# A change to a kernel

A Trainium2 kernel in raw Bass. Each change is traced through the code before it is run; then its result is given, and at the end why.

## The inputs

From the reference program:

~~~python
kernel_name = 'mk_metaformer_d2_conv_nhwc768_r4_8c67d3'
~~~

The reference program's inputs, by name, type and shape:

~~~text
x: float32 [1, 16, 16, 192]
L0_conv_w_qkv: float32 [192, 576]
L0_conv_b_qkv: float32 [576]
L0_conv_w_o: float32 [192, 192]
L0_conv_b_o: float32 [192]
L0_conv_rel_pos_h: float32 [31, 16]
L0_conv_rel_pos_w: float32 [31, 16]
L0_ffn_router_W: float32 [8, 192]
L0_ffn_gate_W_0: float32 [432, 192]
L0_ffn_gate_W_1: float32 [528, 192]
L0_ffn_gate_W_2: float32 [624, 192]
L0_ffn_gate_W_3: float32 [752, 192]
L0_ffn_gate_W_4: float32 [896, 192]
L0_ffn_gate_W_5: float32 [1088, 192]
L0_ffn_gate_W_6: float32 [1312, 192]
L0_ffn_gate_W_7: float32 [1584, 192]
L0_ffn_up_W_0: float32 [432, 192]
L0_ffn_up_W_1: float32 [528, 192]
L0_ffn_up_W_2: float32 [624, 192]
L0_ffn_up_W_3: float32 [752, 192]
L0_ffn_up_W_4: float32 [896, 192]
L0_ffn_up_W_5: float32 [1088, 192]
L0_ffn_up_W_6: float32 [1312, 192]
L0_ffn_up_W_7: float32 [1584, 192]
L0_ffn_down_W_0: float32 [192, 432]
L0_ffn_down_W_1: float32 [192, 528]
L0_ffn_down_W_2: float32 [192, 624]
L0_ffn_down_W_3: float32 [192, 752]
L0_ffn_down_W_4: float32 [192, 896]
L0_ffn_down_W_5: float32 [192, 1088]
L0_ffn_down_W_6: float32 [192, 1312]
L0_ffn_down_W_7: float32 [192, 1584]
L1_conv_qkv_w: float32 [576, 192]
L1_conv_qkv_b: float32 [576]
L1_conv_proj_w: float32 [192, 192]
L1_conv_proj_b: float32 [192]
L1_ffn_gate_w: float32 [8, 192]
L1_ffn_gate_b: float32 [8]
L1_ffn_w1: float32 [8, 768, 192]
L1_ffn_b1: float32 [8, 768]
L1_ffn_w2: float32 [8, 192, 768]
L1_ffn_b2: float32 [8, 192]
~~~

## The kernel

This version passes the check below. Parts that the changes do not touch are left out, as marked.

~~~python
from contextlib import ExitStack
import concourse.bass as bass
from concourse import mybir
P = 128
F32 = mybir.dt.float32
F32R = mybir.dt.float32r
ALU = mybir.AluOpType
ACT = mybir.ActivationFunctionType
AX_X = mybir.AxisListType.X
TOK = 256
TT = TOK // P
GRID = 16
C = 192
CL = C - P
HEADS = 12
HD = C // HEADS
SLOT = 32
HB = P // SLOT
HG = HEADS // HB
QK = HG * P
SCALE = float(HD) ** -0.5
# ... lines 22 to 28 stand in the diff
E = 8
HID0 = [432, 528, 624, 752, 896, 1088, 1312, 1584]
HID1 = 4 * C
BANK = 512
TILES0 = [-(-h // P) for h in HID0]
SIZE0 = [3 * h + n * C for h, n in zip(HID0, TILES0)]
OFF0 = [sum(SIZE0[:e]) for e in range(E + 1)]
TILES1 = HID1 // P
SIZE1 = HID1 + HID1 // 2 + TILES1 * C
W_QK, W_V, W_OUT, W_ROUTER = 0, 2 * QK, 2 * QK + C, 2 * QK + 2 * C
W_END = W_ROUTER + E
# ... lines 40 to 46 stand in the diff
    with ExitStack() as ctx:
        def sb(name, shape, dtype=F32):
            return ctx.enter_context(nc.sbuf_tensor(name, [P] + shape, dtype))
        def sem(name):
            return ctx.enter_context(nc.semaphore(name))
        w0 = sb("w0", [OFF0[E]])
        att_hi = sb("att_hi", [W_END])
        att_lo = sb("att_lo", [W_END])
        par = sb("par", [2, B_END])
        rel_t = sb("rel_t", [2, REL_W])
        const = sb("const", [CONST_W])
        ident, upper = const[:, 0:P], const[:, P:2 * P]
# ... lines 59 to 65 stand in the diff
        x = sb("x", [TT, C])
        xn = sb("xn", [TT, C + CL])
        xnT = sb("xnT", [2, TOK])
        stats = sb("stats", [TT, 6])
        mean_var = sb("mean_var", [TT, 2])
        var_eps = sb("var_eps", [TT])
        rstd = sb("rstd", [TT])
        parts = sb("parts", [6, HG, TOK], F32R)
        q_round, q_parts, k_hi, k_lo, rel_hi, rel_lo = (parts[:, i] for i in range(6))
        scratch = sb("scratch", [SCRATCH])
        used = [0]
        def carve(n):
            used[0] += n
            return scratch[:, used[0] - n:used[0]]
# ... lines 80 to 86 stand in the diff
        oT = sb("oT", [2, TOK])
        used[0] = 0
        chosen = parts[:].rearrange("p a g t -> p (a g t)")[:, 0:TT * E * SLOTS].rearrange("p (t e s) -> p t e s", t=TT, e=E)
        xn_parts = parts[:].rearrange("p a g t -> p (a g t)")[:, TT * E * SLOTS:TT * E * SLOTS + 2 * TT * (C + CL)]
# ... lines 91 to 104 stand in the diff
        pick = sb("pick", [4, TT, E])
        tmp = sb("tmp", [TT, E])
        red = sb("red", [8, TT])
        combT = oT[:, 0, :]
        bank = [ctx.enter_context(nc.psum_tensor(f"bank{i}", [P, BANK], F32)) for i in range(8)]
        x_landed, const_landed, par_landed, rel_landed = (sem(s) for s in ("x_landed", "const_landed", "par_landed", "rel_landed"))
        att_landed = [sem(f"att_landed{i}") for i in range(2)]
# ... lines 112 to 118 stand in the diff
        q_psum, k_psum, v_psum, rel_psum = sem("q_psum"), sem("k_psum"), sem("v_psum"), sem("rel_psum")
        q_ready, q_rounded, q_split = sem("q_ready"), sem("q_rounded"), sem("q_split")
        k_ready, k_rounded, k_split, v_ready = sem("k_ready"), sem("k_rounded"), sem("k_split"), sem("v_ready")
        rel_half, rel_ready, rel_rounded, rel_split = sem("rel_half"), sem("rel_ready"), sem("rel_rounded"), sem("rel_split")
        scores_psum, max_ready, probs_ready = sem("scores_psum"), sem("max_ready"), sem("probs_ready")
        probsT_psum, probsT_vec, probsT_act = sem("probsT_psum"), sem("probsT_vec"), sem("probsT_act")
        o_copied, o_turned = sem("o_copied"), sem("o_turned")
        o_psum, o_ready, oT_psum, oT_ready = sem("o_psum"), sem("o_ready"), sem("oT_psum"), sem("oT_ready")
        proj_psum, x_ready = sem("proj_psum"), sem("x_ready")
        logit_psum, logit_ready, exp_ready = sem("logit_psum"), sem("logit_ready"), sem("exp_ready")
        gate_ready = sem("gate_ready")
        combT_psum, combT_ready, bias2_psum = sem("combT_psum"), sem("combT_ready"), sem("bias2_psum")
        acc_ready = sem("acc_ready")
        xn_rounded, xn_split = sem("xn_rounded"), sem("xn_split")
        picked, place_psum, place_ready, counts_ready = sem("picked"), sem("place_psum"), sem("place_ready"), sem("counts_ready")
        chosen_ready, weighted_ready = sem("chosen_ready"), sem("weighted_ready")
        xe_psum, xe_act, xe_vec = sem("xe_psum"), sem("xe_act"), sem("xe_vec")
        weightedT_psum, weightedT_act, weightedT_vec = sem("weightedT_psum"), sem("weightedT_act"), sem("weightedT_vec")
        moe_done = sem("moe_done")
        def stream_sems(name):
            return {s: sem(f"{s}_{name}") for s in
                    ("up_psum", "silu_ready", "hidden_vec", "hidden_act", "hidden_used", "y_ready", "combined")}
        main = [stream_sems(f"main{layer}") for layer in range(2)]
        over = [[None] + [stream_sems(f"over{layer}_{i}") for i in range(1, PASSES)] for layer in range(2)]
        over_chosen, over_gathered, over_x = (
# ... lines 144 to 157 stand in the diff
            if hidden_by_act(layer, n):
# ... lines 159 to 168 stand in the diff
            return bank[5 + e % 2]
        def extra_passes(eng, layer, body, skipped):
            eng.wait_ge(counts_ready, layer + 1)
            most = eng.value_load(counts[0:1, E:E + 1], min_val=0, max_val=TOK)
            for i in range(1, PASSES):
                with eng.If(most > i * SLOTS):
                    for e in range(E):
                        n = eng.value_load(counts[0:1, e:e + 1], min_val=0, max_val=TOK)
                        with eng.If(n > i * SLOTS):
                            body(i, e)
                        with eng.Else():
# ... lines 180 to 187 stand in the diff
            if turned_by_act(n):
                eng.wait_ge(probsT_act, (n + 1) // 3)
            else:
                eng.wait_ge(probsT_vec, n + 1 - (n + 1) // 3)
        block = ctx.enter_context(nc.Block())
        @block.sync
        def _(sp):
# ... lines 195 to 197 left out
            sp.dma_start(att_lo[0:CL, :], weights_lo[0]).then_inc(att_landed[0], 16)
            sp.dma_start(par[:], params).then_inc(par_landed, 16)
            sp.dma_start(rel_t[:], rel_in).then_inc(rel_landed, 16)
            sp.dma_start(onehot[:], const_in[:, CONST_W:CONST_W + TOK]).then_inc(rel_landed, 16)
            sp.dma_start(bias1[:], bias1_in).then_inc(bias_landed, 16)
            sp.dma_start(bias2[0:E, :], bias2_in).then_inc(bias_landed, 16)
            for e in range(E):
                sp.dma_start(w0[:, OFF0[e]:OFF0[e + 1]], experts0[:, OFF0[e]:OFF0[e + 1]]).then_inc(e0_landed[e], 16)
            sp.wait_ge(logit_psum, 1)
            sp.dma_start(att_hi[:], weights_hi[1]).then_inc(att_landed[1], 16)
            sp.dma_start(att_lo[0:CL, :], weights_lo[1]).then_inc(att_landed[1], 16)
            sp.wait_ge(moe_done, 1)
            for e in range(E):
                sp.dma_start(w0[:, e * SIZE1:(e + 1) * SIZE1], experts1[:, e]).then_inc(e1_landed[e], 16)
            sp.wait_ge(x_ready, 4)
            sp.dma_start(out.rearrange("(t p) c -> p t c", p=P), x[:]).then_inc(out_landed, 16)
            sp.wait_ge(out_landed, 16)
        @block.gpsimd
        def _(pool):
# ... lines 217 to 222 stand in the diff
            for n in range(4):
                pool.wait_ge(stats_ready, n + 1)
                nc.gpsimd.tensor_scalar(var_eps[:], mean_var[:, :, 1], LN_EPS[n], None, ALU.add).then_inc(pool_step, 1)
                pool.wait_ge(pool_step, n + 1)
                nc.gpsimd.tensor_tensor(rstd[:], var_eps[:], small[:, 0:1].to_broadcast([P, TT]), ALU.pow).then_inc(rstd_ready, 1)
                if n % 2 == 0:
                    layer = n // 2
                    for g in range(HG):
                        pool.wait_ge(k_ready, HG * layer + g + 1)
                        pool.wait_ge(k_rounded, HG * layer + g + 1)
                        nc.gpsimd.tensor_tensor(k_lo[:, g], kT[:, g], k_hi[:, g].bitcast(F32), ALU.subtract).then_inc(k_split, 1)
                    if layer == 0:
                        pool.wait_ge(rel_ready, 2 * HG)
                        for g in range(HG):
                            pool.wait_ge(rel_rounded, g + 1)
                            nc.gpsimd.tensor_tensor(rel_lo[:, g], relT[:, g], rel_hi[:, g].bitcast(F32), ALU.subtract).then_inc(rel_split, 1)
                else:
                    layer = n // 2
                    pool.wait_ge(xn_ready, 2 * TT * (n + 1))
# ... lines 242 to 248 stand in the diff
                    for e in range(E):
                        for t in range(TT):
                            nc.gpsimd.tensor_scalar(weighted[:, t, e, :], places, place[:, t, e:e + 1], gate[:, t, e:e + 1],
                                                    ALU.is_equal, ALU.mult).then_inc(weighted_ready, 1)
        @block.scalar
        def _(act):
            def norm_T(n):
                act.wait_ge(xnT_psum, n + 1)
                nc.scalar.copy(xnT[:, 0, :], bank[6][:, 0:TOK]).then_inc(xnT_act, 1)
            def copy_o(layer, g):
                act.wait_ge(o_psum, layer * HEADS + (g + 1) * HB)
                act.wait_ge(q_split, HG * (layer + 1))
                nc.scalar.copy(qT[:, g, :], bank[6 + g % 2][:, 0:TOK]).then_inc(o_copied, 1)
            def copy_weightedT(layer, pair):
                act.wait_ge(weightedT_psum, 4 * layer + pair + 1)
                nc.scalar.copy(weightedT[0:SLOTS, 2 * pair:2 * pair + 2].rearrange("p e t -> p (e t)"),
# ... lines 265 to 289 stand in the diff
                act.wait_ge(q_psum, layer + 1)
                for g in range(HG):
                    for part, done in ((q_round, q_rounded), (qT, q_ready)):
                        nc.scalar.activation(part[:, g, :], bank[g // 2][:, (g % 2) * TOK:(g % 2 + 1) * TOK], ACT.Identity,
                                             bias=par[:, layer, B_QK + g:B_QK + g + 1]).then_inc(done, 1)
                if layer == 0:
                    act.wait_ge(rel_psum, 1)
                    for half in range(2):
                        rows = relT[:].rearrange("p g (r c) -> p r g c", c=GRID)[:, 8 * half:8 * half + 8]
                        nc.scalar.activation(rows, bank[5 + half][:, 0:HG * P].rearrange("p (r g c) -> p r g c", r=8, g=HG),
                                             ACT.Copy, scale=small[:, 1:2]).then_inc(rel_half, 1)
                for h in range(HEADS + 2):
                    if h < HEADS:
                        head = layer * HEADS + h
# ... lines 304 to 309 stand in the diff
                            nc.scalar.activation(probs[:, h % HB, t, :], bank[h % HB][:, t * TOK:(t + 1) * TOK], ACT.Exp,
                                                 bias=neg_max[:, h, t:t + 1]).then_inc(probs_ready, 1)
                    if h >= 2 and turned_by_act(layer * HEADS + h - 2):
                        head = layer * HEADS + h - 2
                        act.wait_ge(probsT_psum, head + 1)
                        if head >= TRING:
                            act.wait_ge(o_psum, head - TRING + 1)
                        nc.scalar.copy(probsT[:, head % TRING], bank[4 + head % 2][:]).then_inc(probsT_act, 1)
                    if h >= HB + 3 and (h - 3) % HB == 0:
                        copy_o(layer, (h - 3) // HB - 1)
                copy_o(layer, HG - 1)
                act.wait_ge(oT_psum, layer + 1)
                nc.scalar.copy(oT[:, 0, :], bank[7][:, 0:TOK]).then_inc(oT_ready, 1)
                nc.scalar.copy(oT[0:CL, 1, :], bank[7][0:CL, TOK:2 * TOK]).then_inc(oT_ready, 1)
                norm_T(2 * layer + 1)
                act.wait_ge(logit_ready, layer + 1)
                nc.scalar.activation(ex[:], logit[:], ACT.Exp).then_inc(exp_ready, 1)
# ... lines 327 to 338 stand in the diff
            steps = [0]
            def step(ins):
                steps[0] += 1
                ins.then_inc(vec_step, 1)
                dve.wait_ge(vec_step, steps[0])
            def norm(n):
                for t in range(TT):
                    step(nc.vector.bn_stats(stats[:, t, :], x[:, t, :]))
                step(nc.vector.bn_aggr(mean_var[:, 0, :], stats[:, 0, :]))
                nc.vector.bn_aggr(mean_var[:, 1, :], stats[:, 1, :]).then_inc(stats_ready, 1)
                dve.wait_ge(rstd_ready, n + 1)
                for t in range(TT):
                    nc.vector.tensor_scalar(xn[:, t, 0:C], x[:, t, :], mean_var[:, t, 0:1], rstd[:, t:t + 1],
                                            ALU.subtract, ALU.mult).then_inc(xn_ready, 1)
                    nc.vector.tensor_scalar(xn[:, t, C:C + CL], x[:, t, P:C], mean_var[:, t, 0:1], rstd[:, t:t + 1],
                                            ALU.subtract, ALU.mult).then_inc(xn_ready, 1)
                dve.wait_ge(xnT_psum, n + 1)
                nc.vector.tensor_copy(xnT[:, 1, :], bank[7][:, 0:TOK]).then_inc(xnT_vec, 1)
            def attend(layer):
# ... lines 358 to 360 left out
                for g in range(HG):
                    for part, done in ((k_hi, k_rounded), (kT, k_ready)):
                        nc.vector.tensor_scalar(part[:, g, :], bank[2 + g // 2][:, (g % 2) * TOK:(g % 2 + 1) * TOK],
                                                par[:, layer, B_QK + HG + g:B_QK + HG + g + 1], SCALE,
                                                ALU.add, ALU.mult).then_inc(done, 1)
                    dve.wait_ge(q_ready, HG * layer + g + 1)
                    dve.wait_ge(q_rounded, HG * layer + g + 1)
                    nc.vector.scalar_tensor_tensor(q_parts[:, g], q_round[:, g].bitcast(F32), small[:, 3:4], qT[:, g],
                                                   ALU.mult, ALU.add).then_inc(q_split, 1)
                dve.wait_ge(v_psum, layer + 1)
                for t in range(TT):
                    nc.vector.tensor_tensor(v1[:, t, :, 0:HD], bank[4][:, t * C:(t + 1) * C].rearrange("p (h d) -> p h d", d=HD),
                                            par[:, layer, B_V:B_V + C].rearrange("p (h d) -> p h d", d=HD), ALU.add).then_inc(v_ready, 1)
                if layer == 0:
                    dve.wait_ge(rel_psum, 2)
                    dve.wait_ge(rel_half, 2)
                    for half, b in enumerate((7, 0)):
                        for g in range(HG):
                            cols = relT[:, g, :].rearrange("p (r c) -> p c r", c=GRID)[:, 8 * half:8 * half + 8]
                            new = bank[b][:, 0:HG * P].rearrange("p (c g r) -> p c g r", c=8, g=HG)[:, :, g]
                            nc.vector.scalar_tensor_tensor(cols, new, small[:, 2:3], cols, ALU.mult, ALU.add).then_inc(rel_ready, 1)
                    dve.wait_ge(rel_ready, 2 * HG)
                    for g in range(HG):
                        nc.vector.tensor_copy(rel_hi[:, g], relT[:, g]).then_inc(rel_rounded, 1)
                for h in range(HEADS + 2):
# ... lines 386 to 389 left out
                    if h >= 2 and not turned_by_act(layer * HEADS + h - 2):
                        head = layer * HEADS + h - 2
                        dve.wait_ge(probsT_psum, head + 1)
                        if head >= TRING:
                            dve.wait_ge(o_psum, head - TRING + 1)
                        nc.vector.tensor_copy(probsT[:, head % TRING], bank[4 + head % 2][:]).then_inc(probsT_vec, 1)
                dve.wait_ge(o_turned, layer + 1)
                for t in range(TT):
                    o = bank[t][:, 0:QK].rearrange("p (h d) -> p h d", d=SLOT)
                    step(nc.vector.reciprocal(o_sum[:, t, :], o[:, :, HD]))
                    nc.vector.tensor_tensor(o_tok[:, t, :].rearrange("p (h d) -> p h d", d=HD), o[:, :, 0:HD],
                                            o_sum[:, t, :].unsqueeze(2).to_broadcast([P, HEADS, HD]), ALU.mult).then_inc(o_ready, 1)
# ... lines 402 to 405 left out
            def round_xn(layer):
                dve.wait_ge(xn_ready, 2 * TT * (2 * layer + 2))
                dve.wait_ge(scores_psum, (layer + 1) * HEADS)
                nc.vector.tensor_copy(xn_hi, xn[:]).then_inc(xn_rounded, 1)
            def bc(a):
                return a.unsqueeze(2).to_broadcast([P, TT, E])
            def route(layer):
# ... lines 413 to 435 left out
                nc.vector.tensor_tensor(pick[:, 3], pick[:, 0], pick[:, 1], ALU.add).then_inc(picked, 1)
                dve.wait_ge(picked, layer + 1)
                last = nc.vector.tensor_tensor(gate[:], gate[:], pick[:, 3], ALU.mult)
                if layer == 1:
                    step(last)
                    step(nc.vector.tensor_reduce(red[:, 5], gate[:], AX_X, ALU.add))
                    step(nc.vector.reciprocal(red[:, 6], red[:, 5]))
                    last = nc.vector.tensor_tensor(gate[:], gate[:], bc(red[:, 6]), ALU.mult)
                last.then_inc(gate_ready, 1)
                dve.wait_ge(place_psum, layer + 1)
                nc.vector.scalar_tensor_tensor(place[:], bank[4][:, 0:TT * E].rearrange("p (t e) -> p t e", e=E), 1.0, pick[:, 3],
                                               ALU.add, ALU.mult).then_inc(place_ready, 1)
                dve.wait_ge(place_ready, layer + 1)
            def copy_weightedT(layer, pair):
                dve.wait_ge(weightedT_psum, 4 * layer + pair + 1)
                nc.vector.tensor_copy(weightedT[0:SLOTS, 2 * pair:2 * pair + 2].rearrange("p e t -> p (e t)"),
                                      weightedT_bank(pair)[0:SLOTS, :]).then_inc(weightedT_vec, 1)
            def copy_y(sems, e):
                if e >= 2:
                    dve.wait_ge(sems["combined"], e - 1)
# ... lines 456 to 480 stand in the diff
                done = over_chosen[layer][i]
                nc.vector.tensor_scalar(over_place[:], place[:, :, e], -float(i * SLOTS), None, ALU.add).then_inc(done, 1)
                dve.wait_ge(done, OVER_CHOSEN * e + 1)
                for t in range(TT):
                    nc.vector.tensor_scalar(chosen[:, t, 0, :], places, over_place[:, t:t + 1], None, ALU.is_equal).then_inc(done, 1)
# ... lines 486 to 495 stand in the diff
                for e in range(E):
                    for t in range(TT):
                        nc.vector.tensor_scalar(chosen[:, t, e, :], places, place[:, t, e:e + 1], None, ALU.is_equal).then_inc(chosen_ready, 1)
                step(nc.vector.tensor_copy(counts[0:1, 0:E], bank[4][0:1, TT * E:(TT + 1) * E]))
                nc.vector.tensor_reduce(counts[0:1, E:E + 1], bank[4][0:1, TT * E:(TT + 1) * E], AX_X, ALU.max).then_inc(counts_ready, 1)
                if layer == 1:
                    dve.wait_ge(combT_psum, 1)
                    nc.vector.tensor_copy(combT[0:E, :], bank[5][0:E, P:P + TOK]).then_inc(combT_ready, 1)
# ... lines 504 to 516 stand in the diff
            norm(0)
            dve.wait_ge(const_landed, 16)
            attend(0)
            norm(1)
            round_xn(0)
# ... lines 522 to 528 stand in the diff
            norm(3)
            round_xn(1)
            route(1)
            experts(1)
            for t in range(TT):
                nc.vector.tensor_tensor(x[:, t, :], x[:, t, :], bank[4][:, t * C:(t + 1) * C], ALU.add).then_inc(x_ready, 2)
        @block.tensor
        def _(pe):
            def norm_T(n):
                pe.wait_ge(xn_ready, 2 * TT * (n + 1))
                if n == 2:
                    pe.wait_ge(moe_done, 1)
                for t in range(TT):
                    cols = slice(t * P, (t + 1) * P)
                    nc.tensor.transpose(bank[6][:, cols], xn[:, t, 0:P], ident)
                    last = nc.tensor.transpose(bank[7][:, cols], xn[:, t, P:C + CL], ident)
                last.then_inc(xnT_psum, 1)
                pe.wait_ge(xnT_act, n + 1)
                pe.wait_ge(xnT_vec, n + 1)
            def project(out_ap, cols):
# ... lines 549 to 554 left out
            def scores(layer, pair):
                heads = (2 * pair, 2 * pair + 1)
                g = heads[0] // HB
                pe.wait_ge(q_split, HG * layer + g + 1)
                pe.wait_ge(k_rounded, HG * layer + g + 1)
                pe.wait_ge(k_split, HG * layer + g + 1)
                if layer == 0:
                    pe.wait_ge(rel_split, g + 1)
                for h in heads:
                    if layer * HEADS + h >= HB:
                        pe.wait_ge(probs_ready, TT * (layer * HEADS + h - HB + 1))
# ... lines 566 to 568 left out
                for t in range(TT):
                    for i, (left, right) in enumerate(terms):
                        for h in heads:
                            b = h % HB
                            rows = slice(SLOT * b, SLOT * (b + 1))
# ... lines 574 to 578 left out
            def turn(layer, h):
# ... lines 580 to 583 left out
                for k in range(TT):
                    for t in range(TT):
                        at = k * TOK + t * P
# ... lines 587 to 599 left out
            def attend(layer):
# ... lines 601 to 611 left out
                pe.wait_ge(q_ready, HG * (layer + 1))
                if layer == 0:
                    pe.wait_ge(rel_landed, 32)
                    for axis, banks in enumerate(((5, 6), (7, 0))):
                        order = "p g (r c) -> p r g c" if axis == 0 else "p g (r c) -> p c g r"
                        lines = qT[:].rearrange(order, c=GRID)
                        for i in range(GRID):
                            window = rel_t[:, axis, GRID - 1 - i:GRID - 1 - i + P]
                            at = (i % 8) * HG * GRID
# ... lines 621 to 623 left out
                    pe.wait_ge(rel_ready, 2 * HG)
                pe.wait_ge(k_ready, HG * (layer + 1))
                pe.wait_ge(v_ready, TT * (layer + 1))
                pe.wait_ge(ones_set, 4)
# ... lines 628 to 636 left out
                pe.wait_ge(o_copied, HG * (layer + 1))
# ... lines 638 to 653 left out
            def router(layer):
                for t in range(TT):
                    last = project_tokens(bank[5][:, t * E:(t + 1) * E], t, slice(W_ROUTER, W_ROUTER + E))
                last.then_inc(logit_psum, 1)
            def places_of(layer):
                pe.wait_ge(picked, layer + 1)
                pe.wait_ge(ones_set, 4)
# ... lines 661 to 667 left out
            def gather(out_ap, c, tokens):
                for i, part in enumerate((xn_hi, xn_lo)):
                    for t in range(TT):
# ... lines 671 to 700 stand in the diff
                    ins = nc.tensor.matmul(bank[4][:, t * C:(t + 1) * C], weightedT[0:SLOTS, buf, t * P:(t + 1) * P], y_out[0:SLOTS, e % 2, :],
                                           start=first and t == 0, stop=last, skip_group_check=True)
                ins.then_inc(sems["combined"], 1)
            def turn_weighted(layer, pair):
                for e in (2 * pair, 2 * pair + 1):
                    pe.wait_ge(weighted_ready, TT * (E * layer + e + 1))
                    for t in range(TT):
                        at = (e % 2) * TOK + t * P
                        last = nc.tensor.transpose(weightedT_bank(pair)[0:SLOTS, at:at + P], weighted[:, t, e, :], ident)
                last.then_inc(weightedT_psum, 1)
            def experts(layer):
                for batch in range(2):
                    pe.wait_ge(chosen_ready, TT * (E * layer + 4 * batch + 4))
                    pe.wait_ge(xn_rounded, layer + 1)
                    pe.wait_ge(xn_split, layer + 1)
                    for c in range(2):
                        gather(bank[2 * batch + c][:, 0:4 * SLOTS], c, lambda t: chosen[:, t, 4 * batch:4 * batch + 4].rearrange("p e s -> p (e s)")).then_inc(xe_psum, 1)
                if layer == 1:
# ... lines 719 to 726 left out
                    for t in range(TT):
                        nc.tensor.matmul(bank[4][:, t * C:(t + 1) * C], combT[0:E, t * P:(t + 1) * P], bias2[0:E, :],
                                         start=t == 0, stop=False, skip_group_check=True)
                for pair in range(3):
# ... lines 731 to 765 stand in the diff
                    pe.wait_ge(over_chosen[layer][i], OVER_CHOSEN * (e + 1))
                    for c in range(2):
                        gather(bank[c][:, 0:SLOTS], c, lambda t: chosen[:, t, 0])
# ... lines 769 to 787 stand in the diff
            pe.wait_ge(const_landed, 16)
            norm_T(0)
            attend(0)
# ... lines 791 to 800 left out
def lay_out(inputs):
# ... lines 802 to 809 left out
    def layer_params(b_qkv, b_out, b_gate):
        apart = heads_apart(b_qkv[None, 0:2 * C].reshape(2, C)).reshape(2 * HG, P).T
        rows = np.concatenate([b_qkv[2 * C:3 * C], b_out, b_gate])
# ... lines 813 to 820 left out
    for axis, name in enumerate(("L0_conv_rel_pos_h", "L0_conv_rel_pos_w")):
        for b in range(HB):
            at = SLOT * b + GRID * axis
# ... lines 824 to 826 left out
    onehot = np.where(slot[:, None] < GRID, key // GRID == slot[:, None], key % GRID == slot[:, None] - GRID)
# ... lines 828 to 833 left out
    for e in range(E):
        gate, up, down = f[f"L0_ffn_gate_W_{e}"].T, f[f"L0_ffn_up_W_{e}"].T, f[f"L0_ffn_down_W_{e}"].T
        down = np.pad(down, ((0, TILES0[e] * P - HID0[e]), (0, 0))).reshape(TILES0[e], P, C)
# ... lines 837 to 839 left out
    lo = w1[P:C].reshape(CL, E, 2, HID1 // 2).transpose(2, 0, 1, 3).reshape(P, E, HID1 // 2)
# ... lines 841 to 858 left out
~~~

## The check

Each version is built for the chip and then run in the instruction-level simulator with its race detector on. The run must end, and the outputs must be finite and agree with the reference within bounds. A version can fail by a data race, a semaphore race, a deadlock, NaN or inf, wrong values, a read of memory that it has not written, or a refusal by the build. The simulator fills memory that was never written with NaN and refuses most reads of bytes that still belong to an earlier tile.

## Change 1, to the kernel above

~~~diff
--- before.py
+++ after.py
@@ -22,7 +22,8 @@
 SLOTS = 96
 PASSES = -(-TOK // SLOTS)
 RING = 4
-LAG = 2
+DEPTH = 4
+LAG = (2, 1)
 TRING = 3
 REL = 2 * GRID - 1
 REL_W = GRID - 1 + P
@@ -40,7 +41,7 @@
 B_QK, B_V, B_O, B_GATE = 0, 2 * HG, 2 * HG + C, 2 * HG + 2 * C
 B_END = B_GATE + E
 CONST_W = 3 * P + 4 + E
-SCRATCH = TT * E * SLOTS + E * TOK + 2 * E * SLOTS + RING * SLOTS + 2 * SLOTS + 2 * C
+SCRATCH = HG * TOK * 3 + (HB + TRING) * TT * TOK
 LN_EPS = [1e-6, 1e-5, 1e-6, 1e-5]
 def metaformer_kernel(nc, x_in, weights_hi, weights_lo, params, rel_in, const_in, experts0, experts1,
                       bias1_in, bias2_in, out):
@@ -59,7 +60,6 @@
         places = const[:, 2 * P:2 * P + SLOTS]
         small = const[:, 3 * P:CONST_W]
         ones = sb("ones", [P])
-        onehot = sb("onehot", [TOK])
         onehot_r = sb("onehot_r", [TOK], F32R)
         bias1 = sb("bias1", [E * TILES1])
         bias2 = sb("bias2", [C])
@@ -80,7 +80,9 @@
         qT, kT, relT = (carve(HG * TOK).rearrange("p (g t) -> p g t", g=HG) for _ in range(3))
         v1 = sb("v1", [TT, HEADS, SLOT])
         neg_max = sb("neg_max", [HEADS, TT])
-        probs = carve(HB * TT * TOK).rearrange("p (h t k) -> p h t k", h=HB, t=TT)
+        probs_room = carve(HB * TT * TOK)
+        probs = probs_room.rearrange("p (h t k) -> p h t k", h=HB, t=TT)
+        onehot = probs_room[:, 0:TOK]
         probsT = carve(TRING * TT * TOK).rearrange("p (h k t) -> p h k t", h=TRING, k=TT)
         o_sum = sb("o_sum", [TT, HEADS])
         o_tok = sb("o_tok", [TT, C])
@@ -91,14 +93,15 @@
         xn_hi, xn_lo = (a.rearrange("p (t c) -> p t c", t=TT) for a in (xn_parts[:, 0:TT * (C + CL)], xn_parts[:, TT * (C + CL):]))
         weighted = carve(TT * E * SLOTS).rearrange("p (t e s) -> p t e s", t=TT, e=E)
         weightedT = carve(E * TOK).rearrange("p (e t) -> p e t", e=E)
-        xe = carve(2 * E * SLOTS).rearrange("p (c e s) -> p c e s", c=2, e=E)
-        hidden = carve(RING * SLOTS).rearrange("p (r s) -> p r s", r=RING)
+        xe_hi = carve(E * SLOTS).rearrange("p (e s) -> p e s", e=E)
+        hidden = carve(RING * 2 * SLOTS).rearrange("p (r u s) -> p r u s", r=RING, u=2)
         silu_g = carve(2 * SLOTS).rearrange("p (r s) -> p r s", r=2)
         y_out = carve(2 * C).rearrange("p (r c) -> p r c", r=2)
+        xe_lo = sb("xe_lo", [E, 2, SLOTS])
         place = sb("place", [TT, E])
         over_place = sb("over_place", [TT])
         counts = ctx.enter_context(nc.sbuf_tensor("counts", [1, E + 1], mybir.dt.int32))
-        acc = sb("acc", [TT, C])
+        acc = xn[:, :, 0:C]
         logit = sb("logit", [TT, E])
         ex = sb("ex", [TT, E])
         gate = sb("gate", [TT, E])
@@ -112,7 +115,7 @@
         e0_landed = [sem(f"e0_landed{i}") for i in range(E)]
         e1_landed = [sem(f"e1_landed{i}") for i in range(E)]
         bias_landed = sem("bias_landed")
-        ones_set = sem("ones_set")
+        ones_set, zeros_set = sem("ones_set"), sem("zeros_set")
         vec_step, pool_step, act_step = sem("vec_step"), sem("pool_step"), sem("act_step")
         stats_ready, rstd_ready, xn_ready = sem("stats_ready"), sem("rstd_ready"), sem("xn_ready")
         xnT_psum, xnT_act, xnT_vec = sem("xnT_psum"), sem("xnT_act"), sem("xnT_vec")
@@ -144,14 +147,15 @@
             [[None] + [sem(f"{s}{layer}_{i}") for i in range(1, PASSES)] for layer in range(2)]
             for s in ("over_chosen", "over_gathered", "over_x"))
         out_landed = sem("out_landed")
-        tiles0 = [(e, t, min(P, HID0[e] - t * P)) for e in range(E) for t in range(TILES0[e])]
-        tiles1 = [(e, t, P) for e in range(E) for t in range(TILES1)]
-        tiles = (tiles0, tiles1)
-        first_tile = [[next(n for n, tile in enumerate(ts) if tile[0] == e) for e in range(E)] + [len(ts)] for ts in tiles]
+        STEPS1 = TILES1 // 2
+        steps0 = [(e, t, min(P, HID0[e] - t * P)) for e in range(E) for t in range(TILES0[e])]
+        steps1 = [(e, t, P) for e in range(E) for t in range(STEPS1)]
+        steps_of_layer = (steps0, steps1)
+        first_step = [[next(n for n, step in enumerate(ss) if step[0] == e) for e in range(E)] + [len(ss)] for ss in steps_of_layer]
         def hidden_by_act(layer, n):
             return layer == 1 and n % 2 == 1
         def hidden_counts(layer, n):
-            act = sum(hidden_by_act(layer, i) for i in range(n))
+            act = n // 2 if layer == 1 else 0
             return n - act, act
         def wait_hidden(eng, layer, sems, n):
             vec, act = hidden_counts(layer, n + 1)
@@ -159,10 +163,11 @@
                 eng.wait_ge(sems["hidden_act"], act)
             else:
                 eng.wait_ge(sems["hidden_vec"], vec)
-        def up_bank(layer, n, part=0):
-            return bank[2 * (n % 2) + part] if layer == 0 else bank[n % 4]
+        def up_bank(n):
+            return bank[n % DEPTH][:, 0:2 * SLOTS].rearrange("p (u s) -> p u s", u=2)
         LAST_PAIR_AT = (2, 0)
         OVER_CHOSEN = 1 + 2 * TT
+        OVER_X = 4
         def weightedT_bank(pair):
             return bank[(5, 6, 7, 7)[pair]]
         def y_bank(e):
@@ -180,8 +185,8 @@
                             for s, k in skipped(i, e):
                                 if k:
                                     eng.drain().then_inc(s, k)
-        def tiles_of(layer, e):
-            return range(first_tile[layer][e], first_tile[layer][e + 1])
+        def steps_of(layer, e):
+            return range(first_step[layer][e], first_step[layer][e + 1])
         def turned_by_act(n):
             return n % 3 == 2
         def wait_probsT(eng, n):
@@ -217,6 +222,11 @@
             nc.gpsimd.memset(v1[:, :, :, HD:HD + 1], 1.0).then_inc(ones_set, 1)
             nc.gpsimd.memset(v1[:, :, :, HD + 1:SLOT], 0.0).then_inc(ones_set, 1)
             nc.gpsimd.memset(ones[:], 1.0).then_inc(ones_set, 1)
+            pool.wait_ge(ones_set, 3)
+            nc.gpsimd.memset(xe_lo[CL:P, :, 0, :], 0.0).then_inc(zeros_set, 1)
+            pool.wait_ge(zeros_set, 1)
+            nc.gpsimd.memset(xe_lo[0:CL, :, 1, :], 0.0).then_inc(zeros_set, 1)
+            pool.wait_ge(zeros_set, 2)
             pool.wait_ge(const_landed, 16)
             pool.wait_ge(rel_landed, 32)
             nc.gpsimd.tensor_copy(onehot_r[:], onehot[:]).then_inc(ones_set, 1)
@@ -242,7 +252,9 @@
                     pool.wait_ge(xn_rounded, layer + 1)
                     nc.gpsimd.tensor_tensor(xn_lo, xn[:], xn_hi.bitcast(F32), ALU.subtract).then_inc(xn_split, 1)
                     if layer == 0:
-                        nc.gpsimd.tensor_tensor(acc[:], x[:], xn[:, :, 0:C], ALU.add).then_inc(acc_ready, 1)
+                        pool.wait_ge(xn_split, 1)
+                        pool.wait_ge(xnT_psum, 2)
+                        nc.gpsimd.tensor_tensor(acc, x[:], acc, ALU.add).then_inc(acc_ready, 1)
                     pool.wait_ge(place_ready, layer + 1)
                     pool.wait_ge(gate_ready, layer + 1)
                     pool.wait_ge(probsT_psum, (layer + 1) * HEADS)
@@ -265,25 +277,26 @@
                                weightedT_bank(pair)[0:SLOTS, :]).then_inc(weightedT_act, 1)
             def stream(layer, sems, ns, main_layer=None):
                 for n in ns:
-                    e, t, m = tiles[layer][n]
+                    e, t, m = steps_of_layer[layer][n]
                     if layer == 0:
                         act.wait_ge(sems["up_psum"], n + 1)
                         if n >= 2:
                             wait_hidden(act, 0, sems, n - 2)
-                        nc.scalar.activation(silu_g[0:m, n % 2, :], up_bank(0, n)[0:m, 0:SLOTS], ACT.Silu).then_inc(sems["silu_ready"], 1)
+                        nc.scalar.activation(silu_g[0:m, n % 2, :], up_bank(n)[0:m, 0], ACT.Silu).then_inc(sems["silu_ready"], 1)
                     elif hidden_by_act(layer, n):
                         act.wait_ge(sems["up_psum"], n + 1)
                         if n >= RING:
                             act.wait_ge(sems["hidden_used"], n - RING + 1)
-                        nc.scalar.activation(hidden[:, n % RING, :], up_bank(1, n)[:, 0:SLOTS], ACT.Relu,
-                                             bias=bias1[:, e * TILES1 + t:e * TILES1 + t + 1]).then_inc(sems["hidden_act"], 1)
+                        for u in range(2):
+                            at = e * TILES1 + u * STEPS1 + t
+                            ins = nc.scalar.activation(hidden[:, n % RING, u], up_bank(n)[:, u], ACT.Relu, bias=bias1[:, at:at + 1])
+                        ins.then_inc(sems["hidden_act"], 1)
                     if main_layer is not None and (e, t) == LAST_PAIR_AT:
                         copy_weightedT(layer, 3)
             def over_counts(layer, i, e):
-                k = first_tile[layer][e + 1] - first_tile[layer][e]
                 if layer == 0:
-                    return [(over[0][i]["silu_ready"], k)]
-                return [(over[1][i]["hidden_act"], hidden_counts(1, first_tile[1][e + 1])[1] - hidden_counts(1, first_tile[1][e])[1])]
+                    return [(over[0][i]["silu_ready"], len(steps_of(0, e)))]
+                return [(over[1][i]["hidden_act"], hidden_counts(1, first_step[1][e + 1])[1] - hidden_counts(1, first_step[1][e])[1])]
             act.wait_ge(par_landed, 16)
             for layer in range(2):
                 norm_T(2 * layer)
@@ -304,6 +317,8 @@
                         act.wait_ge(max_ready, head + 1)
                         if head >= HB:
                             act.wait_ge(probsT_psum, head - HB + 1)
+                        if h == 0 and layer == 0:
+                            act.wait_ge(ones_set, 4)
                         if h == 0 and layer == 1:
                             act.wait_ge(moe_done, 1)
                         for t in range(TT):
@@ -327,12 +342,12 @@
                 act.wait_ge(o_psum, (layer + 1) * HEADS)
                 for batch in range(2):
                     act.wait_ge(xe_psum, 4 * layer + 2 * batch + 1)
-                    nc.scalar.copy(xe[:, 0, 4 * batch:4 * batch + 4].rearrange("p e s -> p (e s)"), bank[2 * batch][:, 0:4 * SLOTS]).then_inc(xe_act, 1)
+                    nc.scalar.copy(xe_hi[:, 4 * batch:4 * batch + 4], bank[2 * batch][:, 0:4 * SLOTS].rearrange("p (e s) -> p e s", e=4)).then_inc(xe_act, 1)
                 copy_weightedT(layer, 1)
                 if layer == 1:
                     act.wait_ge(bias_landed, 32)
-                stream(layer, main[layer], range(len(tiles[layer])), layer)
-                extra_passes(act, layer, lambda i, e: stream(layer, over[layer][i], tiles_of(layer, e)),
+                stream(layer, main[layer], range(len(steps_of_layer[layer])), layer)
+                extra_passes(act, layer, lambda i, e: stream(layer, over[layer][i], steps_of(layer, e)),
                              lambda i, e: over_counts(layer, i, e))
         @block.vector
         def _(dve):
@@ -456,25 +471,24 @@
                 nc.vector.tensor_copy(y_out[0:SLOTS, e % 2, :], y_bank(e)[0:SLOTS, 0:C]).then_inc(sems["y_ready"], 1)
             def stream(layer, sems, ns, end):
                 for n in ns:
-                    e, t, m = tiles[layer][n]
-                    if layer == 0:
-                        dve.wait_ge(sems["silu_ready"], n + 1)
+                    e, t, m = steps_of_layer[layer][n]
+                    if not hidden_by_act(layer, n):
+                        dve.wait_ge(sems["silu_ready"] if layer == 0 else sems["up_psum"], n + 1)
                         if n >= RING:
                             dve.wait_ge(sems["hidden_used"], n - RING + 1)
-                        nc.vector.tensor_tensor(hidden[0:m, n % RING, :], silu_g[0:m, n % 2, :], up_bank(0, n, 1)[0:m, 0:SLOTS],
-                                                ALU.mult).then_inc(sems["hidden_vec"], 1)
+                    if layer == 0:
+                        nc.vector.tensor_tensor(hidden[0:m, n % RING, 0], silu_g[0:m, n % 2, :], up_bank(n)[0:m, 1], ALU.mult).then_inc(sems["hidden_vec"], 1)
                     elif not hidden_by_act(layer, n):
-                        dve.wait_ge(sems["up_psum"], n + 1)
-                        if n >= RING:
-                            dve.wait_ge(sems["hidden_used"], n - RING + 1)
-                        nc.vector.tensor_scalar(hidden[:, n % RING, :], up_bank(1, n)[:, 0:SLOTS],
-                                                bias1[:, e * TILES1 + t:e * TILES1 + t + 1], 0.0, ALU.add, ALU.max).then_inc(sems["hidden_vec"], 1)
-                    if t == LAG and n - t - 1 in ns:
+                        for u in range(2):
+                            at = e * TILES1 + u * STEPS1 + t
+                            ins = nc.vector.tensor_scalar(hidden[:, n % RING, u], up_bank(n)[:, u], bias1[:, at:at + 1], 0.0, ALU.add, ALU.max)
+                        ins.then_inc(sems["hidden_vec"], 1)
+                    if t == LAG[layer] and n - t - 1 in ns:
                         dve.wait_ge(sems["hidden_used"], n - t)
                         copy_y(sems, e - 1)
                     if end == "main" and (e, t) == (1, 0):
                         copy_weightedT(layer, 2)
-                e = tiles[layer][ns[-1]][0]
+                e = steps_of_layer[layer][ns[-1]][0]
                 dve.wait_ge(sems["hidden_used"], ns[-1] + 1)
                 copy_y(sems, e)
             def extra(layer, i, e):
@@ -486,10 +500,12 @@
                     nc.vector.tensor_scalar(weighted[:, t, 0, :], places, over_place[:, t:t + 1], gate[:, t, e:e + 1],
                                             ALU.is_equal, ALU.mult).then_inc(done, 1)
                 dve.wait_ge(over_gathered[layer][i], e + 1)
-                for c in range(2):
-                    nc.vector.tensor_copy(xe[:, c, 0, :], bank[c][:, 0:SLOTS]).then_inc(over_x[layer][i], 1)
+                nc.vector.tensor_copy(xe_hi[:, 0, :], bank[0][:, 0:SLOTS]).then_inc(over_x[layer][i], 1)
+                for half in range(2):
+                    rows = slice(CL * half, CL * (half + 1))
+                    nc.vector.tensor_copy(xe_lo[rows, 0, half, :], bank[1][rows, 0:SLOTS]).then_inc(over_x[layer][i], 1)
                 nc.vector.tensor_copy(weightedT[0:SLOTS, 0, :], bank[7][0:SLOTS, 0:TOK]).then_inc(over_x[layer][i], 1)
-                stream(layer, over[layer][i], tiles_of(layer, e), "over")
+                stream(layer, over[layer][i], steps_of(layer, e), "over")
                 dve.wait_ge(over[layer][i]["combined"], e + 1)
             def experts(layer):
                 dve.wait_ge(scores_psum, (layer + 1) * HEADS)
@@ -504,13 +520,17 @@
                     dve.wait_ge(bias_landed, 32)
                 for batch in range(2):
                     dve.wait_ge(xe_psum, 4 * layer + 2 * batch + 2)
-                    nc.vector.tensor_copy(xe[:, 1, 4 * batch:4 * batch + 4].rearrange("p e s -> p (e s)"), bank[2 * batch + 1][:, 0:4 * SLOTS]).then_inc(xe_vec, 1)
+                    for half in range(2):
+                        rows = slice(CL * half, CL * (half + 1))
+                        nc.vector.tensor_copy(xe_lo[rows, 4 * batch:4 * batch + 4, half, :],
+                                              bank[2 * batch + 1][rows, 0:4 * SLOTS].rearrange("p (e s) -> p e s", e=4)).then_inc(xe_vec, 1)
                 copy_weightedT(layer, 0)
-                stream(layer, main[layer], range(len(tiles[layer])), "main")
+                stream(layer, main[layer], range(len(steps_of_layer[layer])), "main")
                 dve.wait_ge(main[layer]["combined"], E)
                 def skipped(i, e):
-                    vec = hidden_counts(layer, first_tile[layer][e + 1])[0] - hidden_counts(layer, first_tile[layer][e])[0]
-                    return [(over_chosen[layer][i], OVER_CHOSEN), (over_x[layer][i], 3), (over[layer][i]["hidden_vec"], vec), (over[layer][i]["y_ready"], 1)]
+                    vec = hidden_counts(layer, first_step[layer][e + 1])[0] - hidden_counts(layer, first_step[layer][e])[0]
+                    return [(over_chosen[layer][i], OVER_CHOSEN), (over_x[layer][i], OVER_X), (over[layer][i]["hidden_vec"], vec),
+                            (over[layer][i]["y_ready"], 1)]
                 extra_passes(dve, layer, lambda i, e: extra(layer, i, e), skipped)
             dve.wait_ge(x_landed, 16)
             dve.wait_ge(par_landed, 16)
@@ -522,7 +542,7 @@
             route(0)
             experts(0)
             dve.wait_ge(acc_ready, 1)
-            nc.vector.tensor_tensor(x[:], acc[:], bank[4][:, 0:TT * C].rearrange("p (t c) -> p t c", t=TT), ALU.add).then_inc(moe_done, 1)
+            nc.vector.tensor_tensor(x[:], acc, bank[4][:, 0:TT * C].rearrange("p (t c) -> p t c", t=TT), ALU.add).then_inc(moe_done, 1)
             dve.wait_ge(moe_done, 1)
             norm(2)
             attend(1)
@@ -671,30 +691,30 @@
                         last = nc.tensor.matmul(out_ap, part[:, t, c * P:(c + 1) * P], tokens(t),
                                                 start=i == 0 and t == 0, stop=i == 1 and t == TT - 1)
                 return last
-            def gate_up(layer, n, columns):
-                e, t, m = tiles[layer][n]
-                hi, lo = xe[:, 0, columns], xe[:, 1, columns]
+            def first_products(layer, n, x_at):
+                e, t, m = steps_of_layer[layer][n]
                 if layer == 0:
-                    h, at = HID0[e], OFF0[e] + t * P
-                    g_bank, u_bank = up_bank(0, n)[0:m, 0:SLOTS], up_bank(0, n, 1)[0:m, 0:SLOTS]
-                    nc.tensor.matmul(g_bank, w0[:, at:at + m], hi, start=True, stop=False)
-                    nc.tensor.matmul(u_bank, w0[:, at + h:at + h + m], hi, start=True, stop=False)
-                    nc.tensor.matmul(g_bank, w0[0:CL, at + 2 * h:at + 2 * h + m], lo[0:CL], start=False, stop=True)
-                    return nc.tensor.matmul(u_bank, w0[CL:P, at + 2 * h:at + 2 * h + m], lo[CL:P], start=False, stop=True)
-                at = e * SIZE1
-                half = CL * (t // (TILES1 // 2))
-                at_lo = at + HID1 + (t % (TILES1 // 2)) * P
-                out_ap = up_bank(1, n)[:, 0:SLOTS]
-                nc.tensor.matmul(out_ap, w0[:, at + t * P:at + (t + 1) * P], hi, start=True, stop=False)
-                return nc.tensor.matmul(out_ap, w0[half:half + CL, at_lo:at_lo + P], lo[half:half + CL], start=False, stop=True)
-            def down(layer, sems, n, alone):
-                e, t, m = tiles[layer][n]
+                    at = OFF0[e] + t * P
+                    long, short = (at, at + HID0[e]), at + 2 * HID0[e]
+                else:
+                    at = e * SIZE1 + t * P
+                    long, short = (at, at + STEPS1 * P), at + HID1
+                tile = up_bank(n)[0:m]
+                for u in range(2):
+                    nc.tensor.matmul(tile[:, u], w0[:, long[u]:long[u] + m], xe_hi[:, x_at, :], start=u == 0, stop=False,
+                                     skip_group_check=True)
+                return nc.tensor.matmul(tile.rearrange("p u s -> p (u s)"), w0[:, short:short + m],
+                                        xe_lo[:, x_at].rearrange("p u s -> p (u s)"), start=False, stop=True, skip_group_check=True)
+            def down(layer, sems, n):
+                e, t, m = steps_of_layer[layer][n]
                 if t == 0 and e >= 2:
                     pe.wait_ge(sems["y_ready"], e - 1)
                 wait_hidden(pe, layer, sems, n)
-                at = OFF0[e] + 3 * HID0[e] + t * C if layer == 0 else e * SIZE1 + HID1 + HID1 // 2 + t * C
-                nc.tensor.matmul(y_bank(e)[0:SLOTS, 0:C], hidden[0:m, n % RING, :], w0[0:m, at:at + C],
-                                 start=t == 0, stop=n + 1 == first_tile[layer][e + 1]).then_inc(sems["hidden_used"], 1)
+                for u in range(layer + 1):
+                    at = OFF0[e] + 3 * HID0[e] + t * C if layer == 0 else e * SIZE1 + HID1 + HID1 // 2 + (t + u * STEPS1) * C
+                    ins = nc.tensor.matmul(y_bank(e)[0:SLOTS, 0:C], hidden[0:m, n % RING, u], w0[0:m, at:at + C],
+                                           start=t == 0 and u == 0, stop=n + 1 == first_step[layer][e + 1] and u == layer)
+                ins.then_inc(sems["hidden_used"], 1)
             def combine(layer, sems, e, buf, first, last):
                 pe.wait_ge(sems["y_ready"], e + 1)
                 for t in range(TT):
@@ -731,35 +751,33 @@
                     turn_weighted(layer, pair)
                 pe.wait_ge(place_ready, layer + 1)
                 pe.wait_ge(counts_ready, layer + 1)
-                sems, ts = main[layer], tiles[layer]
-                depth = 2 if layer == 0 else 4
+                sems, ss, lag = main[layer], steps_of_layer[layer], LAG[layer]
                 landed = (e0_landed, e1_landed)[layer]
-                for n, (e, t, m) in enumerate(ts):
+                for n, (e, t, m) in enumerate(ss):
                     if t == 0:
                         pe.wait_ge(landed[e], 16)
-                    if n == 0 or (e, t) == (4, 0):
+                    if n == 0:
+                        pe.wait_ge(zeros_set, 2)
+                    if n == 0 or n == 2:
                         pe.wait_ge(xe_act, 2 * layer + (1 if n == 0 else 2))
-                        pe.wait_ge(xe_vec, 2 * layer + (1 if n == 0 else 2))
-                    if n == 1:
-                        pe.wait_ge(xe_act, 2 * layer + 2)
-                        pe.wait_ge(xe_vec, 2 * layer + 2)
-                    if n >= depth:
-                        wait_hidden(pe, layer, sems, n - depth)
-                    if n == LAG:
+                        pe.wait_ge(xe_vec, 4 * layer + (2 if n == 0 else 4))
+                    if n >= DEPTH:
+                        wait_hidden(pe, layer, sems, n - DEPTH)
+                    if n == lag:
                         pe.wait_ge(weightedT_vec, 2 * layer + 1)
                         pe.wait_ge(weightedT_act, 2 * layer + 1)
-                    gate_up(layer, n, e).then_inc(sems["up_psum"], 1)
-                    if n >= LAG:
-                        down(layer, sems, n - LAG, False)
-                    if t == LAG + 1 and e >= 1:
+                    first_products(layer, n, e).then_inc(sems["up_psum"], 1)
+                    if n >= lag:
+                        down(layer, sems, n - lag)
+                    if t == lag + 1 and e >= 1:
                         combine(layer, sems, e - 1, e - 1, layer == 0 and e == 1, False)
                     if (e, t) == LAST_PAIR_AT:
                         pe.wait_ge(weightedT_vec, 2 * layer + 2)
                         turn_weighted(layer, 3)
                     if (e, t) == (6, 0):
                         pe.wait_ge(weightedT_act, 2 * layer + 2)
-                for n in range(len(ts) - LAG, len(ts)):
-                    down(layer, sems, n, False)
+                for n in range(len(ss) - lag, len(ss)):
+                    down(layer, sems, n)
                 combine(layer, sems, E - 1, E - 1, False, True)
                 def extra(i, e):
                     sems = over[layer][i]
@@ -769,19 +787,19 @@
                     for t in range(TT):
                         last = nc.tensor.transpose(bank[7][0:SLOTS, t * P:(t + 1) * P], weighted[:, t, 0, :], ident)
                     last.then_inc(over_gathered[layer][i], 1)
-                    pe.wait_ge(over_x[layer][i], 3 * (e + 1))
-                    ns = tiles_of(layer, e)
+                    pe.wait_ge(over_x[layer][i], OVER_X * (e + 1))
+                    ns = steps_of(layer, e)
                     for n in ns:
-                        if n >= depth:
-                            wait_hidden(pe, layer, sems, n - depth)
-                        gate_up(layer, n, 0).then_inc(sems["up_psum"], 1)
-                        if n - LAG in ns:
-                            down(layer, sems, n - LAG, True)
-                    for n in ns[-LAG:]:
-                        down(layer, sems, n, True)
+                        if n >= DEPTH:
+                            wait_hidden(pe, layer, sems, n - DEPTH)
+                        first_products(layer, n, 0).then_inc(sems["up_psum"], 1)
+                        if n - lag in ns:
+                            down(layer, sems, n - lag)
+                    for n in ns[-lag:]:
+                        down(layer, sems, n)
                     combine(layer, sems, e, 0, False, True)
                 def skipped(i, e):
-                    k = first_tile[layer][e + 1] - first_tile[layer][e]
+                    k = len(steps_of(layer, e))
                     sems = over[layer][i]
                     return [(over_gathered[layer][i], 1), (sems["up_psum"], k), (sems["hidden_used"], k), (sems["combined"], 1)]
                 extra_passes(pe, layer, extra, skipped)
~~~

### Trace

1. Hunks in diff order.
 - Constants: DEPTH=4, LAG=(2,1); SCRATCH resized.
 - `onehot` moves into `probs_room`; `xe` splits into `xe_hi` (scratch) and `xe_lo` (own tensor); `hidden` gains a u axis; `acc` becomes a view of `xn`.
 - `zeros_set` is new. Steps replace tiles, with TILES1/2=3 steps per expert in layer 1. `up_bank(n)` is bank n%4, columns 0:192. OVER_X=4.
 - Pool: two zero memsets, and an in-place `acc` add with two waits.
 - ACT: paired Relu, a wait on `ones_set` 4, the `xe_hi` copy.
 - DVE: paired hidden ops, half copies into `xe_lo`, `xe_vec` counted by 4 per layer.
 - PE: `first_products`, `down` over u, new waits at n==0, n==2 and n==lag.

2. Space. First carve: 3·768 + 2048 + 1536 = 5888, which is SCRATCH. Second carve: weighted 1536, weightedT to 3584, xe_hi to 4352, hidden (4·2·96) to 5120, silu_g to 5312, y_out to 5696; this fits. Whole SBUF in floats: w0 33168 (3·7216 + 60·192), att 2320, par 796, rel_t 286, const 396, ones 128, onehot_r 256, biases 240, x/xn/xnT 1408, the four norm statistics 20, parts 4608, scratch 5888, v1 768, neg_max/o_sum/o_tok/oT 944, xe_lo 1536, small routing tensors 171. The sum is 52933 floats = 211732 bytes. The Trainium skill's SBUF page puts the usable space at about 208 KiB, 212992 bytes. About 1,200 bytes remain; rounding the odd sizes up to 32 bytes costs about 172. It fits narrowly.

3. `onehot` in scratch 2304:2560. Could probs overwrite it before Pool copies it? The DMA lands it (`rel_landed` 32), then Pool's `tensor_copy(onehot_r[:], onehot[:])` raises `ones_set` to 4. The first Exp into `probs` is at h==0, layer 0, behind `act.wait_ge(ones_set, 4)`. qT, kT and relT end at 2304. That wait closes the question.

4. Zeros in `xe_lo`. Pool has exactly three earlier memsets, so `ones_set` 3 can be met. Rows 64:128 of u=0 and rows 0:64 of u=1 become 0. DVE writes rows 0:64 of u=0 and rows 64:128 of u=1, never the zeros. All 128 rows × 192 columns are therefore written before PE reads them: `zeros_set` 2 at n==0, `xe_vec` 4L+2 for batch 0 and 4L+4 at n==2. In an over pass slot 0 is rewritten the same way; 1+2+1 increments equal OVER_X.

5. Values of the merged product. Bank rows 64:128 of gather c=1 hold the duplicate of channels 128:192, because `xn[:, t, C:C + CL]` repeats them. With w0 rows 0:64 = gate and 64:128 = up, u=0 gets only the gate product and u=1 only the up one. Layer 1: `lo` is laid out half 0 on rows 0:64 and half 1 on rows 64:128; `short = at + HID1` includes t·128, the second long slice starts 384 further on, bias index e·6+u·3+t and down offset (t+3u)·C agree.

6. Written bits. u=0 starts with start=True on bank n%4 and clears the bits of the whole bank in the quadrants written. u=1 has start=False, finds clear bits at columns 96:192 and overwrites. The third matmul then adds over all 192. All three have the same m partitions, 16 or 48 included. The PSUM page of the Trainium skill gives this as a usable idiom for disjoint columns.

7. Bank reuse. n=0 writes bank 0 after `xe_act` 2L+1; n=1 writes bank 1 after `xe_vec` 4L+2, both copies of batch 0; n=2 and n=3 write banks 2 and 3 after 2L+2 and 4L+4. The removed n==1 wait guarded the old layout, where step 1 used banks 2 and 3. From n=4, `wait_hidden(n - 4)` covers the bank. In layer 0 DVE reads u=1 only after `silu_ready`, so ACT and DVE never share a bank at once; in layer 1 one engine reads both halves.

8. Layer 1's paired ops increment once, on u=1. Can PE run on an unfinished u=0? Both are on one engine, whose queue the skill calls strict FIFO, and the second one's increment fires on its completion. The operands are disjoint, so no read-after-write lies between the pair. FIFO issue alone is not a stated completion order, so this is the thinnest edge; on one in-order pipeline the later completion follows the earlier one.

9. Layer 1 schedule, 24 steps. n=0: products only. n=1: weightedT waits, products, `down(0)` into bank 5, whose weightedT copy has been waited for. n=3 is (1,0): `down(2)` finishes expert 0. DVE at n=4, t=1, waits `hidden_used` 3 and does `copy_y(0)`; PE at n=5, t=2, combines expert 0 after `y_ready` 1. `down` of (2,0) comes at n=7 and waits `y_ready` 1, met. At n=6 PE waits for `weightedT_vec` 2L+2, which DVE raises at its n=3; ACT then takes pair 3. End: `down(23)`, `hidden_used` 24, `copy_y(7)`, combine. No cycle. `hidden_counts` with n//2 is the number of odd steps.

10. Ring and over passes. `hidden[n%4]` is rewritten at `hidden_used` n-3, raised by `down(n-4)` after its last u. Skips add 3 to `up_psum` and `hidden_used` in layer 1, with vec and act counts by difference; layer 0 uses the tile counts. Steps 2 and 3 of expert 0 in a pass use banks drained by the main pass, since DVE waited for `combined` E.

11. `acc` in `xn`. Readers of xn at norm 1: the rounding copy (`xn_rounded`), Pool's own subtraction (`xn_split` 1), PE's transposes (`xnT_psum` 2). All are waited for before the in-place add. DVE reads it after `acc_ready`, and norm(2) rewrites xn only after `moe_done`. Projections from omitted lines appear to use xnT; that text is not visible.

12. Scratch overlap. `hidden`, `silu_g` and `y_out` now lie on probsT. ACT waits `o_psum` (L+1)·12 and DVE waited for `o_turned`, so PE's reads of probsT are over. In layer 1 ACT's probs wait for `moe_done`.

13. Weighing: no fault was found. The riskiest access is PE's read of `hidden[..., 0]` on the increment of u=1, closed by the single in-order engine and `ins.then_inc`; next is the narrow SBUF room. The forecast is that the version passes.

Verdict before the run: it passes the check (chance of passing: 84 in 100).

### Result

The version passed the check.

## Why change 1 passed

A near version failed with a data race:

~~~text
RaceCondition: Serialization hazard (Pool instruction with Q7 core 4 writing SBUF partitions 64-79 then Pool instruction with Q7 core 0 writing SBUF partitions 64-79): the earlier instruction is Pool instruction #7 and engine Pool is only synchronized with Pool instructions through #4 when the current instruction issues; two Q7 cores both reading, or both writing, the same 16 SBUF partitions at the same time can corrupt data and hang the Pool engine (seen on trn2 hardware). Make the Pool engine wait for the earlier instruction's completion before it issues the current one.
Earlier instruction:
[cut]
~~~

From that version to this one (the hunks that bear on the fault; 4 others are left out):

~~~diff
--- before.py
+++ after.py
@@ -216,6 +223,9 @@
             nc.gpsimd.memset(v1[:, :, :, HD + 1:SLOT], 0.0).then_inc(ones_set, 1)
             nc.gpsimd.memset(ones[:], 1.0).then_inc(ones_set, 1)
+            pool.wait_ge(ones_set, 3)
             nc.gpsimd.memset(xe_lo[CL:P, :, 0, :], 0.0).then_inc(zeros_set, 1)
+            pool.wait_ge(zeros_set, 1)
             nc.gpsimd.memset(xe_lo[0:CL, :, 1, :], 0.0).then_inc(zeros_set, 1)
+            pool.wait_ge(zeros_set, 2)
             pool.wait_ge(const_landed, 16)
             pool.wait_ge(rel_landed, 32)
~~~

The change adds two Pool memsets on half the partitions. `nc.gpsimd.memset(xe_lo[CL:P, :, 0, :], 0.0)` starts at partition 64, so Q7 core 0 writes partitions 64-79. The memset before it, `nc.gpsimd.memset(ones[:], 1.0)`, starts at partition 0, so its core 4 writes those same partitions. The buffers differ; the clash is between cores.

The Trainium skill's GPSIMD page says a core starts its share of the next Pool instruction once its own share is done, so queue order does not part the two. The deciding rule is in the message: two cores both writing the same 16 partitions need the earlier instruction's completion first.

`pool.wait_ge(ones_set, 3)` supplies that, because the `ones` memset raises the third count. The near version lacks the line. Its message names core 4 then core 0 on 64-79, with Pool synchronized only through #4; instruction #7 is likely the `ones` memset.

`pool.wait_ge(zeros_set, 2)` likewise keeps both new memsets ahead of the next full-width Pool copy. Between the two memsets, cores 0 to 3 write 64-127 and then 0-63, so no partition is shared there. A version that lacks only the two `zeros_set` waits was not run.

On a chip. No chip run of this version is shown, and a pass in the simulator leaves that open.

The trace in hindsight. The forecast was right, but the trace never met the hazard on which the near version failed. Of the new Pool wait, step 4 tests only whether "`ones_set` 3 can be met", not why Pool must wait between memsets of different buffers. Step 13 then ranks the `hidden` read as riskiest.

Step 10, "Steps 2 and 3 of expert 0", holds only in layer 0: with 3 steps per expert in layer 1, step 3 is (1,0), as step 9 says. Step 7, "step 1 used banks 2 and 3", holds for the old layer 0; the old layer 1 put it in bank 1. Step 1 calls the PE wait at n==lag new; it stood at `n == LAG` before, and only its step in layer 1 moves. The byte total, 211732, recounts.

The pass settles the SBUF room and the `acc` alias for the simulator. Step 11 rests partly on left-out lines.

To carry over. When a change adds a Pool instruction whose operand starts at a partition other than its neighbour's, count the Q7 cores from each start; if different cores write the same 16 partitions, look for a wait on the earlier one's completion, even when the buffers differ.
